# A change to a kernel

A Trainium2 kernel in raw Bass. Each change is traced through the code before it is run; then its result is given, and at the end why.

## The inputs

From the reference program:

~~~python
kernel_name = 'mk_conv_attn_hybrid_d2_conv_nhwc768_r2_c5be90'
~~~

The reference program's inputs, by name, type and shape:

~~~text
x: float32 [4, 32, 32, 384]
L0_conv_in_proj_w: float32 [384, 384]
L0_conv_conv_w: float32 [192, 1, 3, 3]
L0_conv_conv_b: float32 [192]
L0_conv_x_proj_w: float32 [4, 56, 192]
L0_conv_dt_projs_w: float32 [4, 192, 24]
L0_conv_dt_projs_b: float32 [4, 192]
L0_conv_A_logs: float32 [768, 16]
L0_conv_Ds: float32 [768]
L0_conv_out_norm_g: float32 [192]
L0_conv_out_norm_b: float32 [192]
L0_conv_out_proj_w: float32 [384, 192]
L1_attn_w_qkv: float32 [384, 1152]
L1_attn_b_qkv: float32 [1152]
L1_attn_w_proj: float32 [384, 384]
L1_attn_b_proj: float32 [384]
L1_ffn_router_w: float32 [384, 8]
L1_ffn_w1: float32 [8, 384, 1536]
L1_ffn_b1: float32 [8, 1536]
L1_ffn_w2: float32 [8, 1536, 384]
L1_ffn_b2: float32 [8, 384]
~~~

## The kernel

This version passes the check below. Parts that the changes do not touch are left out, as marked.

~~~python
from contextlib import ExitStack
import concourse.bass as bass
from concourse import mybir
ALU = mybir.AluOpType
ACT = mybir.ActivationFunctionType
AX = mybir.AxisListType
F32 = mybir.dt.float32
BF16 = mybir.dt.bfloat16
U32 = mybir.dt.uint32
B, HW, C, DI, N, R, K = 4, 32, 384, 192, 16, 24, 4
S = HW * HW
T = B * S
P = 128
CT = C // P
H2 = P // 2
J = DI // H2
NP = B // 2
NQ = NP * 2 * J
OJ = 2 * J
PART = 3
DR = 2 * R
SR = 2 * N
BR = PART * SR
UN = 2 * N
HALF = S // 2
DELTA_AT = (9, 11, 12)
POOL_AT = 12
DT_AT = 4
ACT_AT = (5, 6, 7, 8, 10)
RING = 4
HRING = 8
LAG = 4
ON_POOL = (2, 5, 8, 11, 14)
LEAD = 3
AHEAD = 4
PADW = HW + 2
TAPS, PE_TAPS = 9, 5
NT = T // P
TB = S // P
NH = 12
HD = C // NH
E, M = 8, 1536
MT = M // P
CAP = T // E
CPT = CAP // P
GRP = 32
A_LOG_MAX = 84.0
DROPPED = 100000.0
CW = C + 2
TURN_AT = 1
class Count:
    def __init__(self, eng, sem):
        self.eng, self.sem, self.base, self.n, self.loop, self.per = eng, sem, 0, 0, None, 0
    def enter(self, i, per):
        self.base, self.n, self.loop, self.per = self.base + self.n, 0, i, per
    def leave(self, trips):
        assert self.n == self.per, (self.n, self.per)
        self.base, self.n, self.loop = self.base + self.per * trips, 0, None
    def step(self, ins):
        ins.then_inc(self.sem, 1)
        self.n += 1
        v = self.base + self.n
        return v if self.loop is None else self.loop * self.per + v
    def link(self, ins):
        self.eng.wait_ge(self.sem, self.step(ins))
def pool_units(u):
    return u // N * len(ON_POOL) + sum(n in ON_POOL for n in range(u % N))
POOL_UNITS = [u for u in range(UN) if u % N in ON_POOL]
VEC_UNITS = UN - len(POOL_UNITS)
def fed(slot, before=UN):
    return sum(u % HRING == slot for u in POOL_UNITS if u < before)
class Region:
    def __init__(self, arena, start, end):
        self.arena, self.at, self.end = arena, start, end
    def take(self, *dims, dtype=F32, rows=P):
        n = 1
        for d in dims:
            n *= d
        cols = n // 2 if dtype == BF16 else n
        assert self.at + cols <= self.end, (self.at, cols, self.end)
        v = self.arena[0:rows, self.at:self.at + cols]
        self.at += cols
        if dtype != F32:
            v = v.bitcast(dtype)
        if len(dims) > 1:
            names = [f"d{i}" for i in range(len(dims))]
            v = v.rearrange(f"p ({' '.join(names)}) -> p {' '.join(names)}", **dict(zip(names[1:], dims[1:])))
        return v
def hybrid_block_kernel(nc, a, out):
    with ExitStack() as ctx:
        def sem(name):
            return ctx.enter_context(nc.semaphore(name))
        bc_dram = nc.dram_tensor("bc_parts", (2 * NP, BR, 2, 2, S), BF16, kind="Internal").ap()
        b_dram = nc.dram_tensor("b_rows", (2 * NP, 2, SR, S), F32, kind="Internal").ap()
        z_dram = nc.dram_tensor("z_scratch", (NP, P, J, S), F32, kind="Internal").ap()
        slot_in = nc.dram_tensor("slot_in", (E * CAP, CW), F32, kind="Internal").ap()
        tok_dram = nc.dram_tensor("tokens", (T, C), F32, kind="Internal").ap()
        COLS = 53200
        arena = ctx.enter_context(nc.sbuf_tensor("arena", [P, COLS], F32))
        ALWAYS = 3700
        XY = ALWAYS + NQ * S
        BCD = XY + 12 * S
        always = Region(arena, 0, ALWAYS)
        ident, ones = always.take(P), always.take(P)
        eps_col = always.take(1)
# ... lines 106 to 113 left out
        xy = Region(arena, ALWAYS, XY).take(NQ, S)
        rb = Region(arena, XY, BCD)
        bc = rb.take(2, 2, 2, S, dtype=BF16)
        dts = rb.take(2 * NP, 2, S)
        ra = Region(arena, XY, BCD)
        xt = ra.take(2, CT, S)
        w_in, conv_w = ra.take(CT, 2, J, P), ra.take(J, TAPS)
        gn_sel, gn_back = ra.take(CT, GRP), ra.take(CT, P)
        bst, mv, chan = ra.take(2, CT, 2, 6), ra.take(2, CT, 2), ra.take(2, CT, 2)
        gst, gaff, caff = ra.take(2, 4), ra.take(2, 2), ra.take(2, CT, 2)
        rw = Region(arena, BCD, COLS - CPT * CW)
        z_sb, xpad, conv_diag = rw.take(J, S), rw.take(J, PADW, PADW), rw.take(J, PE_TAPS, P)
        tap_sum = rw.take(2, S)
        xproj_w = rw.take(K, J, P)
        parts = rw.take(2, PART, S, dtype=BF16)
        rest = rw.take(2, S)
        rows = rw.take(2, S)
        blank = Region(arena, COLS - CPT * CW, COLS).take(CPT, CW)
        rs = Region(arena, BCD, COLS - CPT * CW)
        t_abs, t_w = rs.take(S), rs.take(S)
        dlt, dux, decay = rs.take(2, S), rs.take(2, S), rs.take(RING, S)
        hst, c_sb = rs.take(HRING, S), rs.take(RING, S)
        wdt_cur = rs.take(2, P)
        tok = Region(arena, XY, BCD).take(NT, C)
        R4 = XY + NT * C
        r4 = Region(arena, R4, COLS - CPT * CW)
        w_out, mean_w = r4.take(J, C), r4.take(P)
# ... lines 141 to 172 left out
        ps = ctx.enter_context(nc.psum_tensor("ps", [P, 8, 512], F32))
        def pair_of_banks(b):
            return ps[:, b:b + 2, :].rearrange("p b c -> p (b c)")
        SLOT3 = [pair_of_banks(b) for b in (0, 2, 4)]
        B_PS = [pair_of_banks(0), pair_of_banks(2)]
        C_PS, Y_PS = pair_of_banks(4), pair_of_banks(6)
        OP_PAIR, OP_BACK, OP_SEEN = (2, 4, 6, 4), (8, 4, 8, 4), 8
        def op_bank(i, r):
            return OP_PAIR[i] + r
# ... lines 182 to 185 left out
        a_cut, a_exp, setup = sem("a_clamped"), sem("a_exp"), sem("dve_setup")
        chan_ok, grp_ok, gaff_ok, caff_ok, xn_ok = (sem(n) for n in ("channel_stats", "group_sums", "group_affine", "channel_affine", "xn_ready"))
        ip_ok, ev_free, xh_ok, xT_ok = sem("slot_filled"), sem("slot_free"), sem("xh_padded"), sem("x_by_columns")
        xp_ok, hi_ok, mid_ok, split_ok, dts_ok = (sem(n) for n in ("xproj_filled", "split_hi", "split_mid", "split_steps", "dt_rows_copied"))
        conv_ok = sem("taps_added")
        bc_st, bc_ld = [sem("bc_stored0"), sem("bc_stored1")], sem("bc_loaded")
        rows_ok, rows_st, in_ok = sem("rows_copied"), [sem("rows_stored0"), sem("rows_stored1")], sem("input_on_pool")
        b_ld = [sem(f"b_row{i}") for i in range(HRING)]
        wdt_ok, dt_ok, dtev_ok, lost_ok, ln_ok = (sem(n) for n in ("dt_weights", "dt_filled", "dt_evacuated", "lost_part", "ln_ready"))
        d_ok, du_ok, pd_ok = sem("delta_ready"), sem("delta_x_ready"), sem("delta_uncorrected")
        u_ok, w_ok = sem("u_ready"), sem("w_ready")
        b_ok, c_ok, c_free, dec_ok = (sem(n) for n in ("b_spread", "c_spread", "c_copied", "decay_ready"))
        p1_ok, sc_ok, p2_ok, ya_ok, yev_ok = (sem(n) for n in ("input_ready", "scanned", "readout_ready", "y_added", "y_evacuated"))
# ... lines 199 to 216 left out
        CONSTS = [
# ... lines 218 to 222 left out
        LD_C = 16 * len(CONSTS)
        PLACED = 16 * 2 * PART
        block = ctx.enter_context(nc.Block())
        def settled(eng):
            eng.sem_inc(passed, 1)
        @block.sync
        def _(sp):
# ... lines 230 to 236 left out
            for e in range(E):
                sp.dma_start(slot_in[e * CAP:(e + 1) * CAP].rearrange("(p i) c -> p (i c)", i=CPT), blank.rearrange("p i c -> p (i c)")).then_inc(zero_st, 16)
            def store_z(p):
                for r in range(2):
                    sp.wait_ge(ev_free, 3 + p * 9 + (3 * r + 3))
                    lo = H2 * (1 - r)
                    sp.dma_start(z_dram[p, H2 * r:H2 * r + H2], z_sb[lo:lo + H2]).then_inc(z_st[r], 16)
# ... lines 244 to 248 left out
            store_z(NP - 1)
            def load_bc(po):
                sp.dma_start(bc[0:BR, po % 2], bc_dram[po]).then_inc(bc_ld, 16)
            for p in range(NP):
                for k in range(K):
                    o, dr = k % 2, k // 2
                    sp.wait_ge(split_ok, p * (2 * K) + (4 + 2 * k + 2))
                    for part in range(PART):
                        for m in range(2):
                            sp.dma_start(bc_dram[p * 2 + o, part * SR:part * SR + SR, dr, m],
                                         parts[H2 + m * SR:H2 + m * SR + SR, k % 2, part]).then_inc(bc_st[k % 2], 16)
                    sp.wait_ge(rows_ok, p * K + (k + 1))
                    sp.dma_start(b_dram[p * 2 + o, dr], rows[H2:H2 + SR, k % 2]).then_inc(rows_st[k % 2], 16)
                if p == 0:
                    for o in range(2):
                        sp.wait_ge(bc_st[o], 1 + K // 2 * PLACED)
                    load_bc(0)
                    load_bc(1)
            def b_row(q, u):
                dr, n = divmod(u, N)
                sp.wait_ge(ya_ok, q * UN + u + 1)
                for im in range(2):
                    sp.dma_start(hst[H2 * im:H2 * im + H2, u % HRING],
                                 b_dram[q // J, dr, im * N + n].partition_broadcast(H2)).then_inc(b_ld[u % HRING], 16)
            for k in range(2):
                sp.wait_ge(z_st[k], 1 + 16 * NP)
                sp.wait_ge(bc_st[k], 1 + K * NP // 2 * PLACED)
                sp.wait_ge(rows_st[k], 1 + K * NP // 2 * 16)
            for U in range(NQ * UN):
                if U % UN in POOL_UNITS:
                    b_row(U // UN, U % UN)
# ... lines 280 to 288 left out
            sp.dma_start(z4, z_dram[0, :, :, 0:HALF]).then_inc(ld_z, 16)
            sp.dma_start(tok, a["x_tok"]).then_inc(ld_t, 16)
            sp.wait_ge(zero_st, 16 * E)
            for dst, name in ((w_kv, "w_kv"), (w_qT, "w_qT"), (w_p, "w_p"), (bkv, "b_kv"), (head_mask, "head_mask"),
                              (rt_w, "router_w"), (bproj[0:1], "b_proj"), (rank8, "rank"), (tri, "tri")):
                sp.dma_start(dst, a[name]).then_inc(ld5, 16)
            with nc.sync.Fori(1, 2 * NP) as c:
                sp.wait_ge(yg_ok, 1 + c * J)
                sp.dma_start(z4, z_dram[c // 2, :, :, bass.ts(c % 2, HALF)]).then_inc(ld_z, 16)
            sp.wait_ge(ta_ok, OP_SEEN + NT)
            w1_v = a["w1"].rearrange("e (t p) m -> e p t m", p=P)
            w2_v = a["w2"].rearrange("e (t p) c -> e p t c", p=P)
# ... lines 301 to 315 left out
            def slots_in(e):
                sp.wait_ge(xt_ok, e * CT)
                sp.wait_ge(meta_ok, e)
                sp.dma_start(xe, slot_in_v[e]).then_inc(ld_xe, 16)
            slots_in(1)
            with nc.sync.Fori(0, E // 2 - 1) as g:
                for s in range(2):
                    e = g * 2 + s
                    sp.wait_ge(og_ok, 1 + e * CPT + CPT)
                    sp.dma_start(w1[s], w1_v[g * 2 + (s + 2)]).then_inc(ld_w[s], 16)
                    sp.dma_start(w2[s], w2_v[g * 2 + (s + 2)]).then_inc(ld_w[s], 16)
                    slots_in(g * 2 + (s + 2))
            sp.wait_ge(out_st, 16 * B)
            sp.wait_ge(yo_st, 16 * NT)
        @block.gpsimd
        def _(pool):
            pool.memset(xpad, 0.0).then_inc(pool_set, 1)
            pool.memset(eps_col, 1e-5).then_inc(pool_set, 1)
            pool.memset(blank[:, :, 0:C], 0.0).then_inc(pool_set, 1)
            pool.memset(blank[:, :, C:CW], DROPPED).then_inc(pool_set, 1)
            nc.gpsimd.iota(token, [[P, NT]], base=0, channel_multiplier=1).then_inc(token_ok, 1)
            pool.sem_inc(p2_ok, RING)
            pool.sem_inc(x2s_ok, 2)
            with nc.gpsimd.Fori(0, NP) as p:
                for j in range(J):
                    pool.wait_ge(ev_free, 3 + p * 9 + (6 + j + 1))
                    nc.gpsimd.tensor_copy(xy[:, p * OJ + (J + j), :].rearrange("p (w h) -> p w h", h=HW),
                                          xy[:, p * OJ + j, :].rearrange("p (h w) -> p w h", w=HW)).then_inc(xT_ok, 1)
            def delta_x(q, dr):
                pool.wait_ge(d_ok, q * 2 + (dr + 1))
                nc.gpsimd.tensor_tensor(dux[:, dr], dlt[:, dr], xy[:, q, :], ALU.mult).then_inc(du_ok, 1)
            def make_input(q, u):
                dr, slot = u // N, u % HRING
                pool.wait_ge(du_ok, q * 2 + (dr + 1))
                pool.wait_ge(b_ld[slot], q * (32 * fed(slot)) + 32 * (fed(slot, u) + 1))
                nc.gpsimd.tensor_tensor(hst[:, slot], hst[:, slot], dux[:, dr], ALU.mult).then_inc(in_ok, 1)
            def read_outs(q, last):
                for u in range(UN):
                    dr, n = divmod(u, N)
                    U = q * UN + u
                    if u + LEAD < UN:
                        if u + LEAD in POOL_UNITS:
                            make_input(q, u + LEAD)
                    elif not last and u + LEAD - UN in POOL_UNITS:
                        make_input(q + 1, u + LEAD - UN)
                    pool.wait_ge(sc_ok, U + 3)
                    pool.wait_ge(c_free, U + 2)
                    nc.gpsimd.tensor_tensor(hst[:, u % HRING], hst[:, u % HRING], c_sb[:, u % RING], ALU.mult).then_inc(p2_ok, 1)
                    if n == POOL_AT and not (last and dr):
                        delta_x(q + dr, 1 - dr)
            pool.wait_ge(xT_ok, NP * J)
            delta_x(0, 0)
            for u in range(LEAD):
                if u in POOL_UNITS:
# ... lines 370 to 373 left out
            with nc.gpsimd.Fori(0, B) as b:
                for i in range(TB):
                    pool.wait_ge(x2_ok, b * TB + (i + 1))
                    nc.gpsimd.tensor_copy(x2[:, b * TB + i, 0:C], x2_cur[:, i]).then_inc(x2s_ok, 1)
            pool.wait_ge(idx_ok, 1)
            pool.wait_ge(zero_st, 16 * E)
            pool.wait_ge(x2s_ok, 2 + NT)
            for i in range(NT):
                pool.indirect_dma_start(out=slot_in, out_offset=bass.IndirectOffsetOnAxis(ap=slot_s[:, i:i + 1], axis=0),
                                        in_=x2[:, i, :], in_offset=None, bounds_check=E * CAP - 1,
                                        oob_is_err=False).then_inc(scat, 16)
            def residuals(e, s):
                pool.wait_ge(meta_ok, e + 1)
                for i in range(CPT):
                    pool.indirect_dma_start(out=res[:, i, :], out_offset=None, in_=tok_dram,
                                            in_offset=bass.IndirectOffsetOnAxis(ap=from_row[:, s, i:i + 1], axis=0),
                                            bounds_check=T - 1, oob_is_err=False).then_inc(res_ld, 16)
            def rows_out(e, s):
                for i in range(CPT):
                    pool.wait_ge(fin_ok, e * CPT + (i + 1))
                    pool.indirect_dma_start(out=out, out_offset=bass.IndirectOffsetOnAxis(ap=to_row[:, s, i:i + 1], axis=0),
                                            in_=yo[:, i, :], in_offset=None, bounds_check=T - 1,
                                            oob_is_err=False).then_inc(yo_st, 16)
            pool.wait_ge(tok_st, 16 * B)
            pool.wait_ge(out_st, 16 * B)
            residuals(0, 0)
            for e in range(E):
# ... lines 401 to 404 left out
        def _(act):
            chain = Count(act, act_c)
            act.sem_inc(ev_free, 3)
            act.sem_inc(dts_ok, 2)
            act.sem_inc(c_free, 1)
            act.sem_inc(tpc_ok, 2)
            for s in (t2c_ok, lgc_ok, og_ok):
# ... lines 412 to 416 left out
            with nc.scalar.Fori(0, NP) as p:
                for r in range(2):
# ... lines 419 to 421 left out
                    for j in range(J):
# ... lines 423 to 425 left out
                        nc.scalar.activation(xpad[lo:lo + H2, j, 1:1 + HW, 1:1 + HW],
                                             SLOT3[n % 3][lo:lo + H2].rearrange("p (h w) -> p h w", w=HW),
                                             ACT.Copy).then_inc(xh_ok, 1)
                        nc.scalar.activation(z_sb[zlo:zlo + H2, j], SLOT3[n % 3][zlo:zlo + H2], ACT.Silu).then_inc(ev_free, 1)
                for j in range(J):
                    act.wait_ge(conv_ok, p * J + (2 + j + 1))
                    settled(act)
                    nc.scalar.activation(xy[:, p * OJ + j, :], SLOT3[j], ACT.Silu, bias=conv_b[:, j:j + 1]).then_inc(ev_free, 1)
            def delta_weights(q, dr):
                nc.scalar.activation(wdt_cur[0:DR, dr], dt_w[0:DR, q % OJ, dr, :], ACT.Copy).then_inc(wdt_ok, 1)
            delta_weights(0, 0)
            with nc.scalar.Fori(0, NP) as p:
                for k in range(K):
                    o, dr = k % 2, k // 2
                    act.wait_ge(xp_ok, p * K + (k + 1))
                    act.wait_ge(bc_st[k % 2], p * (K * PLACED // 2) + (1 + k // 2 * PLACED))
                    act.wait_ge(rows_st[k % 2], p * (K * 16 // 2) + (1 + k // 2 * 16))
                    nc.scalar.activation(rows[H2:H2 + SR, k % 2], SLOT3[k % 2][H2:H2 + SR], ACT.Copy).then_inc(rows_ok, 1)
                    nc.scalar.activation(parts[H2:P, k % 2, 0], SLOT3[k % 2][H2:P], ACT.Copy).then_inc(hi_ok, 1)
                    nc.scalar.activation(dts[0:DR, p * 2 + o, dr, :], SLOT3[k % 2][0:DR], ACT.Copy).then_inc(dts_ok, 1)
                    act.wait_ge(split_ok, p * (2 * K) + (4 + 2 * k + 1))
                    nc.scalar.activation(parts[H2:P, k % 2, 1], rest[H2:P, k % 2], ACT.Copy).then_inc(mid_ok, 1)
            u_made = [None]
            def delta_parts(q, dr, step):
# ... lines 450 to 460 left out
                elif step == 2:
                    act.wait_ge(act_c, u_made[0])
                    nc.scalar.activation(dux[:, dr], t_abs, ACT.Exp, scale=-1.0).then_inc(u_ok, 1)
                elif step == 3:
                    act.wait_ge(u_ok, jq + 1)
                    nc.scalar.activation(t_w, dux[:, dr], ACT.Identity, bias=ones[:, 0:1]).then_inc(w_ok, 1)
                else:
                    act.wait_ge(lost_ok, jq + 1)
                    nc.scalar.activation(t_w, t_w, ACT.Ln).then_inc(ln_ok, 1)
            def units(q, first, last):
                for u in range(UN):
                    dr, n = divmod(u, N)
                    U = q * UN + u
                    if n == 0:
                        act.wait_ge(d_ok, q * 2 + (dr + 1))
                    kept = 2 if n in ON_POOL else RING
                    dst = B_PS[u % 2] if n in ON_POOL else decay[:, u % RING]
                    if not (first and u < kept):
                        act.wait_ge(sc_ok, U + (3 - kept))
                        settled(act)
                    nc.scalar.activation(dst, dlt[:, dr], ACT.Exp,
                                         scale=a_neg[:, q % OJ, dr, n:n + 1]).then_inc(dec_ok, 1)
                    if n == ACT_AT[0] and not (last and dr):
                        delta_parts(q + dr, 1 - dr, 0)
                    act.wait_ge(c_ok, U + 1)
                    act.wait_ge(p2_ok, U + 1)
                    nc.scalar.activation(c_sb[:, u % RING], C_PS, ACT.Copy).then_inc(c_free, 1)
                    if not (last and dr):
                        nq, nd = q + dr, 1 - dr
                        if n == 1:
                            delta_weights(nq, nd)
                        if n in ACT_AT[1:]:
                            delta_parts(nq, nd, ACT_AT.index(n))
# ... lines 494 to 496 left out
            for step in range(len(ACT_AT)):
                delta_parts(0, 0, step)
            act.wait_ge(split_ok, 4 + 2 * K * NP)
            for k in range(2):
                act.wait_ge(bc_st[k], 1 + K * NP // 2 * PLACED)
                act.wait_ge(rows_st[k], 1 + K * NP // 2 * 16)
            act.wait_ge(setup, 2)
            units(0, True, False)
            PER = 2
# ... lines 506 to 523 left out
            def turned(b, i):
                act.wait_ge(tp_ok, b * TB + (2 + i + 1))
                act.wait_ge(at_ok, 1 + b * TB)
                nc.scalar.activation(xnT[:, :, i * P:(i + 1) * P],
                                     ps[:, i % 2, 0:C].rearrange("p (t c) -> p t c", t=CT), ACT.Copy).then_inc(tpc_ok, 1)
            def x2_turned(b, i, bank):
                act.wait_ge(t2_ok, b * TB + (i + 2))
                act.wait_ge(lg_ok, b * TB + (i + 1))
                nc.scalar.activation(x2T[:, i % 2], ps[:, bank, 0:C].rearrange("p (t c) -> p t c", t=CT),
                                     ACT.Copy).then_inc(t2c_ok, 1)
            def logits_out(b):
                act.wait_ge(lg_ok, b * TB + (2 + TB))
                settled(act)
                nc.scalar.activation(logit[:, bass.ts(b, TB), :], ps[:, 7, C:C + TB * E].rearrange("p (i e) -> p i e", e=E),
                                     ACT.Copy).then_inc(lgc_ok, 1)
# ... lines 539 to 569 left out
            def slots_turned(e, s):
                for t in range(CT):
                    act.wait_ge(xt_ok, e * CT + (t + 1))
                    nc.scalar.activation(xeT[:, s, t], ps[:, t, :], ACT.Copy).then_inc(xtc_ok, 1)
# ... lines 574 to 597 left out
        def _(pe):
# ... lines 599 to 638 left out
            with nc.tensor.Fori(0, NP) as p:
                for k in range(K):
                    o = k % 2
                    pe.wait_ge(split_ok, p * (2 * K) + (2 * k + 1))
                    pe.wait_ge(dts_ok, p * K + (k + 1))
                    for h in range(2):
                        for j in range(J):
                            mm = pe.matmul(SLOT3[k % 2][:, h * 512:(h + 1) * 512], xproj_w[:, k, j],
                                           xy[:, p * OJ + (o * J + j), h * 512:(h + 1) * 512],
                                           start=(j == 0), stop=(j == J - 1))
                    mm.then_inc(xp_ok, 1)
            def spread(q, u, m, dst):
                dr, n = divmod(u, N)
                for h in range(2):
                    mm = pe.matmul(dst[:, h * 512:(h + 1) * 512], sel_lhs[0:BR, n],
                                   bc[0:BR, q % OJ // J, dr, m, h * 512:(h + 1) * 512], start=True, stop=True)
                return mm
            def delta_product(q, dr):
                pe.wait_ge(wdt_ok, q * 2 + (dr + 1))
                for h in range(2):
                    mm = pe.matmul(C_PS[:, h * 512:(h + 1) * 512], wdt_cur[0:DR, dr],
                                   dts[0:DR, q // J, dr, h * 512:(h + 1) * 512], start=True, stop=True)
                mm.then_inc(dt_ok, 1)
            def add_y(q, u):
                if u == 0 and not (isinstance(q, int) and q == 0):
                    pe.wait_ge(yev_ok, q)
                pe.wait_ge(p2_ok, q * UN + (u + 1 + RING))
                for h in range(2):
                    mm = pe.matmul(Y_PS[:, h * 512:(h + 1) * 512], ident, hst[:, u % HRING, h * 512:(h + 1) * 512],
                                   start=(u == 0), stop=(u == UN - 1))
                mm.then_inc(ya_ok, 1)
            def add_trailing_y(q, u, first):
                if u >= LAG:
                    add_y(q, u - LAG)
                elif not first:
                    add_y(q - 1, UN - LAG + u)
            def tile_steps(q, first, last):
                if not first and not last:
                    pe.wait_ge(bc_ld, 16 * (q // J + 1))
                for u in range(UN):
                    dr, n = divmod(u, N)
                    U = q * UN + u
                    if n not in ON_POOL:
                        pe.wait_ge(sc_ok, U + 1)
                        spread(q, u, 0, B_PS[u % 2]).then_inc(b_ok, 1)
                    after_dt = n == DT_AT + 1 and not (last and dr)
                    if after_dt:
                        add_trailing_y(q, u, first)
                        pe.wait_ge(dtev_ok, q * 2 + (dr + 2))
                    pe.wait_ge(c_free, U + 1)
                    spread(q, u, 1, C_PS).then_inc(c_ok, 1)
                    if not after_dt:
                        add_trailing_y(q, u, first)
                    if n == DT_AT and not (last and dr):
                        pe.wait_ge(c_free, U + 2)
                        delta_product(q + dr, 1 - dr)
            pe.wait_ge(dts_ok, 2 + 1)
            delta_product(0, 0)
            pe.wait_ge(split_ok, 4 + 2 * K * NP)
            pe.wait_ge(dts_ok, 2 + K * NP)
            pe.wait_ge(bc_ld, 16 * 2)
            pe.wait_ge(dtev_ok, 1)
            tile_steps(0, True, False)
            with nc.tensor.Fori(1, NQ - 1) as q:
# ... lines 703 to 707 left out
            def mean_sums(c):
                pe.wait_ge(yt_ok, c * J + J)
                for j in range(J):
                    mm = pe.matmul(ps[:, 0, :], mean_w, yt[:, j], start=(j == 0), stop=(j == J - 1))
                mm.then_inc(mean_ok, 1)
            def square_sums(c):
                pe.wait_ge(sq_ok, c * J + J)
                for j in range(J):
                    mm = pe.matmul(ps[:, 1, :], mean_w, ysq[:, j], start=(j == 0), stop=(j == J - 1))
                mm.then_inc(var_ok, 1)
            def out_proj(c, i):
                if i == 0:
                    pe.wait_ge(yg_ok, 1 + c * J + J)
                for r in range(2):
                    pe.wait_ge(ta_ok, c * 8 + (OP_SEEN + 2 * i + r + 1 - OP_BACK[i]))
                for j in range(J):
                    for r in range(2):
                        lo, hi = H2 * r, H2 * r + H2
                        mm = pe.matmul(ps[:, op_bank(i, r), 0:C], yg[lo:hi, j, i * P:(i + 1) * P], w_out[lo:hi, j],
                                       start=(j == 0), stop=(j == J - 1))
                        if j == J - 1:
                            mm.then_inc(op_ok, 1)
            def gated_steps(c, last):
                out_proj(c, 0)
                out_proj(c, 1)
                if not last:
                    mean_sums(c + 1)
                out_proj(c, 2)
                if not last:
                    square_sums(c + 1)
                out_proj(c, 3)
# ... lines 739 to 745 left out
            def turn(b, i):
                pe.wait_ge(xn5_ok, b * TB + (i + 1))
                pe.wait_ge(tpc_ok, b * TB + (i + 1))
                for t in range(CT):
                    mm = pe.transpose(ps[:, i % 2, t * P:(t + 1) * P], xn5[:, i % 2, t * P:(t + 1) * P], ident)
                mm.then_inc(tp_ok, 1)
            def add_gram(b, i):
                if i == 0:
                    pe.wait_ge(ta2_ok, 1 + b * TB)
                for t in range(CT):
                    mm = pe.matmul(ps[:, 2 + t, 0:C + 1], xn5[:, i % 2, t * P:(t + 1) * P], xn5[:, i % 2],
                                   start=(i == 0), stop=(i == TB - 1))
                mm.then_inc(gr_ok, 1)
            def turn_x2(b, i, bank):
                if i == 0:
                    pe.wait_ge(lgc_ok, 1 + b)
                pe.wait_ge(x2_ok, b * TB + (i + 1))
                for t in range(CT):
                    mm = pe.transpose(ps[:, bank, t * P:(t + 1) * P], x2_cur[:, i, t * P:(t + 1) * P], ident)
                mm.then_inc(t2_ok, 1)
            def logits(b, i):
                pe.wait_ge(t2c_ok, 1 + b * TB + (i + 1))
                for t in range(CT):
                    mm = pe.matmul(ps[:, 7, C + i * E:C + (i + 1) * E], x2T[:, i % 2, t], rt_w[:, t],
                                   start=(t == 0), stop=(t == CT - 1))
                mm.then_inc(lg_ok, 1)
            def router_step(b, s):
                if s >= 1:
                    logits(b, s - 1)
                if s < TB:
                    turn_x2(b, s, 7)
# ... lines 777 to 833 left out
            def turn_slots(e):
                pe.wait_ge(ld_xe, e * 16 + 16)
                for t in range(CT):
                    for i in range(CPT):
                        mm = pe.transpose(ps[:, t, i * P:(i + 1) * P], xe[:, i, t * P:(t + 1) * P], ident)
                    mm.then_inc(xt_ok, 1)
# ... lines 840 to 870 left out
        def _(dve):
# ... lines 872 to 930 left out
            with nc.vector.Fori(0, NP) as p:
                for k in range(K):
# ... lines 933 to 937 left out
                    nc.vector.tensor_tensor(parts[H2:P, k % 2, 2], rest[H2:P, k % 2], parts[H2:P, k % 2, 1],
                                            ALU.subtract).then_inc(split_ok, 1)
            def delta(q, dr, step):
                jq = q * 2 + dr
# ... lines 942 to 952 left out
            def evacuate_y(q):
                dve.wait_ge(ya_ok, q * UN + (UN + HRING))
                dve.wait_ge(du_ok, q * 2 + 2)
                nc.vector.scalar_tensor_tensor(out=xy[:, q, :], in0=xy[:, q, :], scalar=d_sum[:, q % OJ, :], in1=Y_PS,
                                               op0=ALU.mult, op1=ALU.add).then_inc(yev_ok, 1)
            def scans(q, first, last):
                for u in range(UN):
                    dr, n = divmod(u, N)
                    U = q * UN + u
# ... lines 962 to 964 left out
                        evacuate_y(q - 1)
                    h, slot = hst[:, u % HRING], B_PS[u % 2]
                    if n in ON_POOL:
                        f, x = slot, h
                        dve.wait_ge(in_ok, q * len(POOL_UNITS) + (pool_units(u) + 1))
                        dve.wait_ge(dec_ok, U + 1)
                    else:
                        f, x = decay[:, u % RING], slot
                        seen = q * VEC_UNITS + (u - pool_units(u) + 1)
                        dve.wait_ge(b_ok, seen)
                        nc.vector.tensor_tensor(x, x, dux[:, dr], ALU.mult).then_inc(p1_ok, 1)
                        dve.wait_ge(p1_ok, seen)
                        dve.wait_ge(dec_ok, U + 1)
                        dve.wait_ge(ya_ok, U + 1)
                    if dr:
                        h, f, x = h[:, ::-1], f[:, ::-1], x[:, ::-1]
                    nc.vector.tensor_tensor_scan(h, f, x, 0.0, ALU.mult, ALU.add).then_inc(sc_ok, 1)
                    if n in DELTA_AT and not (last and dr):
                        delta(q + dr, 1 - dr, DELTA_AT.index(n))
# ... lines 984 to 991 left out
            def add_orders(c):
                p, h = c // 2, c % 2
                dve.wait_ge(yg_ok, 1 + c * J)
                for j in range(J):
                    nc.vector.tensor_tensor(yt[:, j].rearrange("p (h w) -> p h w", w=HW),
                                            xy[:, p * OJ + j, :].rearrange("p (h w) -> p h w", w=HW)[:, bass.ts(h, HW // 2), :],
                                            xy[:, p * OJ + (J + j), :].rearrange("p (w h) -> p h w", h=HW)[:, bass.ts(h, HW // 2), :],
                                            ALU.add).then_inc(yt_ok, 1)
            def centre(c):
                dve.wait_ge(mean_ok, c + 1)
                for j in range(J):
                    nc.vector.tensor_tensor(yt[:, j], yt[:, j], ps[:, 0, :], ALU.subtract).then_inc(yc_ok, 1)
            def scale_down(c):
                dve.wait_ge(std_ok, c + 1)
                chain.link(nc.vector.reciprocal(rst4, rst4))
                for j in range(J):
                    nc.vector.tensor_tensor(yt[:, j], yt[:, j], rst4, ALU.mult).then_inc(yn_ok, 1)
            def gate_y(c):
                dve.wait_ge(ld_z, c * 16 + 16)
                dve.wait_ge(op_ok, 1 + c * 8)
                for j in range(J):
                    dve.wait_ge(af_ok, c * J + (j + 1))
                    nc.vector.tensor_tensor(yg[:, j], yt[:, j], z4[:, j], ALU.mult).then_inc(yg_ok, 1)
# ... lines 1015 to 1036 left out
            def gated_steps(c, last):
                if not last:
                    add_orders(c + 1)
                add_tokens(c, range(2))
                if not last:
                    centre(c + 1)
                add_tokens(c, range(2, 3))
                if not last:
                    scale_down(c + 1)
                    gate_y(c + 1)
                add_tokens(c, range(3, 4))
# ... lines 1048 to 1061 left out
            def attend(b, g):
                for i in range(4 * g, 4 * g + 4):
                    dve.wait_ge(at_ok, 1 + b * TB + (i + 1))
                    row = tok[:, b * TB + i, :]
                    nc.vector.tensor_tensor(row, row, ps[:, 3 + i % 2, 0:C], ALU.add).then_inc(ta2_ok, 1)
            def stats(b, g):
                dve.wait_ge(ta2_ok, 1 + b * TB + (4 * g + 4))
                settled(dve)
                for i in range(4 * g, 4 * g + 4):
                    ins = nc.vector.bn_stats(bst5[:, i], tok[:, b * TB + i, :])
                chain.link(ins)
                settled(dve)
                for i in range(4 * g, 4 * g + 4):
                    ins = nc.vector.bn_aggr(mv5[:, i], bst5[:, i])
                ins.then_inc(tvar_ok, 1)
            def normalise(b, g):
                dve.wait_ge(tstd_ok, b * 2 + (g + 2))
                chain.link(nc.vector.reciprocal(rstd5[:, 4 * g:4 * g + 4], rstd5[:, 4 * g:4 * g + 4]))
                dve.wait_ge(t2_ok, 1 + b * TB)
                dve.wait_ge(x2s_ok, 2 + b * TB)
                for i in range(4 * g, 4 * g + 4):
                    nc.vector.tensor_scalar(x2_cur[:, i], tok[:, b * TB + i, :], mv5[:, i, 0:1], rstd5[:, i],
                                            ALU.subtract, ALU.mult).then_inc(x2_ok, 1)
            chain.link(nc.vector.memset(xn5[:, :, C:C + 1], 1.0))
            def token_norm(b, i):
                dve.wait_ge(gr_ok, b * TB + (i + 1))
                nc.vector.tensor_scalar(xn5[:, i % 2, 0:C], tok[:, b * TB + i, :], tstat[:, b * TB + i, 0:1],
                                        trstd[:, b * TB + i, :], ALU.subtract, ALU.mult).then_inc(xn5_ok, 1)
# ... lines 1090 to 1148 left out
            def owners(e, s):
                dve.wait_ge(ld_xe, e * 16 + 16)
                nc.vector.tensor_copy(to_row[:, s], xe[:, :, C])
                nc.vector.tensor_scalar(from_row[:, s], xe[:, :, C], float(T - 1), None, ALU.min)
                nc.vector.tensor_copy(g_slot[:, s], xe[:, :, C + 1]).then_inc(meta_ok, 1)
# ... lines 1154 to 1176 left out
def _layouts(i):
# ... lines 1178 to 1193 left out
    for im in range(2):
# ... lines 1195 to 1201 left out
    for im in range(2):
# ... lines 1203 to 1209 left out
    rows = lambda v: v.reshape((CT, P) + v.shape[1:]).swapaxes(0, 1)
# ... lines 1211 to 1229 left out
    d["head_mask"] = np.tile((pp[:, None] // HD == pp[None] // HD).astype(f) / np.sqrt(f(HD)), (1, CT))
# ... lines 1231 to 1233 left out
def kernel(**inputs):
# ... lines 1235 to 1240 left out
    for name, v in _layouts({k: np.asarray(v) for k, v in inputs.items()}).items():
# ... lines 1242 to 1244 left out
        aps[name] = nc.dram_tensor(f"in_{name}", v.shape, dt, kind="ExternalInput").ap()
    out = nc.dram_tensor("out_0", (T, C), F32, kind="ExternalOutput").ap()
# ... lines 1247 to 1250 left out
~~~

## The check

Each version is built for the chip and then run in the instruction-level simulator with its race detector on. The run must end, and the outputs must be finite and agree with the reference within bounds. A version can fail by a data race, a semaphore race, a deadlock, NaN or inf, wrong values, a read of memory that it has not written, or a refusal by the build. The simulator fills memory that was never written with NaN and refuses most reads of bytes that still belong to an earlier tile. The race detector takes semaphore waits and drains, with what follows from them, as order. Queue order serves between TensorE's matmuls and transposes, except in the row-tile case below; on another engine it does not order a compute instruction's write after an earlier compute instruction's read, whatever the distance. It also counts as data races, when nothing orders them, two engines on one PSUM bank and 32-partition quadrant, reads included; two matmuls from different row tiles of one tiling mode into one bank and quadrant; and two Pool instructions in which different Q7 cores both read or both write the same 16 partitions, the cores being counted from each operand's start partition. A wait on an engine's compute instruction covers its earlier compute instructions. Most reads of SBUF or PSUM bytes last written under another tensor's name are refused, padding included.

## Change 1, to the kernel above

~~~diff
--- before.py
+++ after.py
@@ -29,10 +29,10 @@
 ACT_AT = (5, 6, 7, 8, 10)
 RING = 4
 HRING = 8
-LAG = 4
-ON_POOL = (2, 5, 8, 11, 14)
-LEAD = 3
-AHEAD = 4
+LAG = 5
+ON_POOL = (1, 4, 6, 9, 12, 14)
+LEAD = 4
+XRING = 4
 PADW = HW + 2
 TAPS, PE_TAPS = 9, 5
 NT = T // P
@@ -67,8 +67,7 @@
     return u // N * len(ON_POOL) + sum(n in ON_POOL for n in range(u % N))
 POOL_UNITS = [u for u in range(UN) if u % N in ON_POOL]
 VEC_UNITS = UN - len(POOL_UNITS)
-def fed(slot, before=UN):
-    return sum(u % HRING == slot for u in POOL_UNITS if u < before)
+assert len(POOL_UNITS) % XRING == 0
 class Region:
     def __init__(self, arena, start, end):
         self.arena, self.at, self.end = arena, start, end
@@ -91,6 +90,7 @@
         def sem(name):
             return ctx.enter_context(nc.semaphore(name))
         bc_dram = nc.dram_tensor("bc_parts", (2 * NP, BR, 2, 2, S), BF16, kind="Internal").ap()
+        dt_dram = nc.dram_tensor("dt_rows", (2 * NP, 2, DR, S), F32, kind="Internal").ap()
         b_dram = nc.dram_tensor("b_rows", (2 * NP, 2, SR, S), F32, kind="Internal").ap()
         z_dram = nc.dram_tensor("z_scratch", (NP, P, J, S), F32, kind="Internal").ap()
         slot_in = nc.dram_tensor("slot_in", (E * CAP, CW), F32, kind="Internal").ap()
@@ -99,7 +99,8 @@
         arena = ctx.enter_context(nc.sbuf_tensor("arena", [P, COLS], F32))
         ALWAYS = 3700
         XY = ALWAYS + NQ * S
-        BCD = XY + 12 * S
+        BCD = XY + 8 * S
+        PRO = XY + 12 * S
         always = Region(arena, 0, ALWAYS)
         ident, ones = always.take(P), always.take(P)
         eps_col = always.take(1)
@@ -114,14 +115,14 @@
         xy = Region(arena, ALWAYS, XY).take(NQ, S)
         rb = Region(arena, XY, BCD)
         bc = rb.take(2, 2, 2, S, dtype=BF16)
-        dts = rb.take(2 * NP, 2, S)
-        ra = Region(arena, XY, BCD)
+        dts = rb.take(2, 2, S)
+        ra = Region(arena, XY, PRO)
         xt = ra.take(2, CT, S)
         w_in, conv_w = ra.take(CT, 2, J, P), ra.take(J, TAPS)
         gn_sel, gn_back = ra.take(CT, GRP), ra.take(CT, P)
         bst, mv, chan = ra.take(2, CT, 2, 6), ra.take(2, CT, 2), ra.take(2, CT, 2)
         gst, gaff, caff = ra.take(2, 4), ra.take(2, 2), ra.take(2, CT, 2)
-        rw = Region(arena, BCD, COLS - CPT * CW)
+        rw = Region(arena, PRO, COLS - CPT * CW)
         z_sb, xpad, conv_diag = rw.take(J, S), rw.take(J, PADW, PADW), rw.take(J, PE_TAPS, P)
         tap_sum = rw.take(2, S)
         xproj_w = rw.take(K, J, P)
@@ -132,9 +133,9 @@
         rs = Region(arena, BCD, COLS - CPT * CW)
         t_abs, t_w = rs.take(S), rs.take(S)
         dlt, dux, decay = rs.take(2, S), rs.take(2, S), rs.take(RING, S)
-        hst, c_sb = rs.take(HRING, S), rs.take(RING, S)
+        hst, c_sb, xin = rs.take(HRING, S), rs.take(RING, S), rs.take(XRING, S)
         wdt_cur = rs.take(2, P)
-        tok = Region(arena, XY, BCD).take(NT, C)
+        tok = Region(arena, XY, XY + NT * C).take(NT, C)
         R4 = XY + NT * C
         r4 = Region(arena, R4, COLS - CPT * CW)
         w_out, mean_w = r4.take(J, C), r4.take(P)
@@ -186,11 +187,11 @@
         a_cut, a_exp, setup = sem("a_clamped"), sem("a_exp"), sem("dve_setup")
         chan_ok, grp_ok, gaff_ok, caff_ok, xn_ok = (sem(n) for n in ("channel_stats", "group_sums", "group_affine", "channel_affine", "xn_ready"))
         ip_ok, ev_free, xh_ok, xT_ok = sem("slot_filled"), sem("slot_free"), sem("xh_padded"), sem("x_by_columns")
-        xp_ok, hi_ok, mid_ok, split_ok, dts_ok = (sem(n) for n in ("xproj_filled", "split_hi", "split_mid", "split_steps", "dt_rows_copied"))
+        xp_ok, hi_ok, mid_ok, split_ok = (sem(n) for n in ("xproj_filled", "split_hi", "split_mid", "split_steps"))
         conv_ok = sem("taps_added")
         bc_st, bc_ld = [sem("bc_stored0"), sem("bc_stored1")], sem("bc_loaded")
         rows_ok, rows_st, in_ok = sem("rows_copied"), [sem("rows_stored0"), sem("rows_stored1")], sem("input_on_pool")
-        b_ld = [sem(f"b_row{i}") for i in range(HRING)]
+        b_ld = [sem(f"b_row{i}") for i in range(XRING)]
         wdt_ok, dt_ok, dtev_ok, lost_ok, ln_ok = (sem(n) for n in ("dt_weights", "dt_filled", "dt_evacuated", "lost_part", "ln_ready"))
         d_ok, du_ok, pd_ok = sem("delta_ready"), sem("delta_x_ready"), sem("delta_uncorrected")
         u_ok, w_ok = sem("u_ready"), sem("w_ready")
@@ -249,6 +250,7 @@
             store_z(NP - 1)
             def load_bc(po):
                 sp.dma_start(bc[0:BR, po % 2], bc_dram[po]).then_inc(bc_ld, 16)
+                sp.dma_start(dts[0:DR, po % 2], dt_dram[po].rearrange("d r s -> r d s")).then_inc(bc_ld, 16)
             for p in range(NP):
                 for k in range(K):
                     o, dr = k % 2, k // 2
@@ -257,23 +259,28 @@
                         for m in range(2):
                             sp.dma_start(bc_dram[p * 2 + o, part * SR:part * SR + SR, dr, m],
                                          parts[H2 + m * SR:H2 + m * SR + SR, k % 2, part]).then_inc(bc_st[k % 2], 16)
-                    sp.wait_ge(rows_ok, p * K + (k + 1))
+                    sp.wait_ge(rows_ok, 2 + p * K + (k + 1))
                     sp.dma_start(b_dram[p * 2 + o, dr], rows[H2:H2 + SR, k % 2]).then_inc(rows_st[k % 2], 16)
+                    sp.dma_start(dt_dram[p * 2 + o, dr], rows[0:DR, k % 2]).then_inc(rows_st[k % 2], 16)
                 if p == 0:
                     for o in range(2):
                         sp.wait_ge(bc_st[o], 1 + K // 2 * PLACED)
+                        sp.wait_ge(rows_st[o], 1 + K // 2 * 32)
                     load_bc(0)
                     load_bc(1)
             def b_row(q, u):
                 dr, n = divmod(u, N)
-                sp.wait_ge(ya_ok, q * UN + u + 1)
+                x = q * len(POOL_UNITS) + pool_units(u)
+                if x >= XRING:
+                    old_q, old = divmod(x - XRING, len(POOL_UNITS))
+                    sp.wait_ge(sc_ok, old_q * UN + POOL_UNITS[old] + 3)
                 for im in range(2):
-                    sp.dma_start(hst[H2 * im:H2 * im + H2, u % HRING],
-                                 b_dram[q // J, dr, im * N + n].partition_broadcast(H2)).then_inc(b_ld[u % HRING], 16)
+                    sp.dma_start(xin[H2 * im:H2 * im + H2, x % XRING],
+                                 b_dram[q // J, dr, im * N + n].partition_broadcast(H2)).then_inc(b_ld[x % XRING], 16)
             for k in range(2):
                 sp.wait_ge(z_st[k], 1 + 16 * NP)
                 sp.wait_ge(bc_st[k], 1 + K * NP // 2 * PLACED)
-                sp.wait_ge(rows_st[k], 1 + K * NP // 2 * 16)
+                sp.wait_ge(rows_st[k], 1 + K * NP // 2 * 32)
             for U in range(NQ * UN):
                 if U % UN in POOL_UNITS:
                     b_row(U // UN, U % UN)
@@ -345,22 +352,24 @@
                 pool.wait_ge(d_ok, q * 2 + (dr + 1))
                 nc.gpsimd.tensor_tensor(dux[:, dr], dlt[:, dr], xy[:, q, :], ALU.mult).then_inc(du_ok, 1)
             def make_input(q, u):
-                dr, slot = u // N, u % HRING
+                dr, x = u // N, pool_units(u)
                 pool.wait_ge(du_ok, q * 2 + (dr + 1))
-                pool.wait_ge(b_ld[slot], q * (32 * fed(slot)) + 32 * (fed(slot, u) + 1))
-                nc.gpsimd.tensor_tensor(hst[:, slot], hst[:, slot], dux[:, dr], ALU.mult).then_inc(in_ok, 1)
+                pool.wait_ge(b_ld[x % XRING], q * (32 * len(POOL_UNITS) // XRING) + 32 * (x // XRING + 1))
+                nc.gpsimd.tensor_tensor(xin[:, x % XRING], xin[:, x % XRING], dux[:, dr], ALU.mult).then_inc(in_ok, 1)
             def read_outs(q, last):
-                for u in range(UN):
+                for u in range(0, UN, 2):
                     dr, n = divmod(u, N)
                     U = q * UN + u
-                    if u + LEAD < UN:
-                        if u + LEAD in POOL_UNITS:
-                            make_input(q, u + LEAD)
-                    elif not last and u + LEAD - UN in POOL_UNITS:
-                        make_input(q + 1, u + LEAD - UN)
-                    pool.wait_ge(sc_ok, U + 3)
-                    pool.wait_ge(c_free, U + 2)
-                    nc.gpsimd.tensor_tensor(hst[:, u % HRING], hst[:, u % HRING], c_sb[:, u % RING], ALU.mult).then_inc(p2_ok, 1)
+                    for ahead in (u + LEAD, u + LEAD + 1):
+                        if ahead < UN:
+                            if ahead in POOL_UNITS:
+                                make_input(q, ahead)
+                        elif not last and ahead - UN in POOL_UNITS:
+                            make_input(q + 1, ahead - UN)
+                    pool.wait_ge(sc_ok, U + 4)
+                    pool.wait_ge(c_free, U + 3)
+                    h, c = u % HRING, u % RING
+                    nc.gpsimd.tensor_tensor(hst[:, h:h + 2], hst[:, h:h + 2], c_sb[:, c:c + 2], ALU.mult).then_inc(p2_ok, 2)
                     if n == POOL_AT and not (last and dr):
                         delta_x(q + dr, 1 - dr)
             pool.wait_ge(xT_ok, NP * J)
@@ -405,7 +414,7 @@
         def _(act):
             chain = Count(act, act_c)
             act.sem_inc(ev_free, 3)
-            act.sem_inc(dts_ok, 2)
+            act.sem_inc(rows_ok, 2)
             act.sem_inc(c_free, 1)
             act.sem_inc(tpc_ok, 2)
             for s in (t2c_ok, lgc_ok, og_ok):
@@ -439,10 +448,9 @@
                     o, dr = k % 2, k // 2
                     act.wait_ge(xp_ok, p * K + (k + 1))
                     act.wait_ge(bc_st[k % 2], p * (K * PLACED // 2) + (1 + k // 2 * PLACED))
-                    act.wait_ge(rows_st[k % 2], p * (K * 16 // 2) + (1 + k // 2 * 16))
-                    nc.scalar.activation(rows[H2:H2 + SR, k % 2], SLOT3[k % 2][H2:H2 + SR], ACT.Copy).then_inc(rows_ok, 1)
+                    act.wait_ge(rows_st[k % 2], p * (K * 32 // 2) + (1 + k // 2 * 32))
+                    nc.scalar.activation(rows[0:H2 + SR, k % 2], SLOT3[k % 2][0:H2 + SR], ACT.Copy).then_inc(rows_ok, 1)
                     nc.scalar.activation(parts[H2:P, k % 2, 0], SLOT3[k % 2][H2:P], ACT.Copy).then_inc(hi_ok, 1)
-                    nc.scalar.activation(dts[0:DR, p * 2 + o, dr, :], SLOT3[k % 2][0:DR], ACT.Copy).then_inc(dts_ok, 1)
                     act.wait_ge(split_ok, p * (2 * K) + (4 + 2 * k + 1))
                     nc.scalar.activation(parts[H2:P, k % 2, 1], rest[H2:P, k % 2], ACT.Copy).then_inc(mid_ok, 1)
             u_made = [None]
@@ -499,7 +507,7 @@
             act.wait_ge(split_ok, 4 + 2 * K * NP)
             for k in range(2):
                 act.wait_ge(bc_st[k], 1 + K * NP // 2 * PLACED)
-                act.wait_ge(rows_st[k], 1 + K * NP // 2 * 16)
+                act.wait_ge(rows_st[k], 1 + K * NP // 2 * 32)
             act.wait_ge(setup, 2)
             units(0, True, False)
             PER = 2
@@ -640,7 +648,7 @@
                 for k in range(K):
                     o = k % 2
                     pe.wait_ge(split_ok, p * (2 * K) + (2 * k + 1))
-                    pe.wait_ge(dts_ok, p * K + (k + 1))
+                    pe.wait_ge(rows_ok, p * K + (k + 1))
                     for h in range(2):
                         for j in range(J):
                             mm = pe.matmul(SLOT3[k % 2][:, h * 512:(h + 1) * 512], xproj_w[:, k, j],
@@ -657,7 +665,7 @@
                 pe.wait_ge(wdt_ok, q * 2 + (dr + 1))
                 for h in range(2):
                     mm = pe.matmul(C_PS[:, h * 512:(h + 1) * 512], wdt_cur[0:DR, dr],
-                                   dts[0:DR, q // J, dr, h * 512:(h + 1) * 512], start=True, stop=True)
+                                   dts[0:DR, q % OJ // J, dr, h * 512:(h + 1) * 512], start=True, stop=True)
                 mm.then_inc(dt_ok, 1)
             def add_y(q, u):
                 if u == 0 and not (isinstance(q, int) and q == 0):
@@ -674,7 +682,7 @@
                     add_y(q - 1, UN - LAG + u)
             def tile_steps(q, first, last):
                 if not first and not last:
-                    pe.wait_ge(bc_ld, 16 * (q // J + 1))
+                    pe.wait_ge(bc_ld, 32 * ((q + 1) // J + 1))
                 for u in range(UN):
                     dr, n = divmod(u, N)
                     U = q * UN + u
@@ -692,11 +700,11 @@
                     if n == DT_AT and not (last and dr):
                         pe.wait_ge(c_free, U + 2)
                         delta_product(q + dr, 1 - dr)
-            pe.wait_ge(dts_ok, 2 + 1)
+            pe.wait_ge(rows_ok, 2 + K * NP)
+            pe.wait_ge(bc_ld, 2 * 32)
             delta_product(0, 0)
             pe.wait_ge(split_ok, 4 + 2 * K * NP)
-            pe.wait_ge(dts_ok, 2 + K * NP)
-            pe.wait_ge(bc_ld, 16 * 2)
+            pe.wait_ge(rows_ok, 2 + K * NP)
             pe.wait_ge(dtev_ok, 1)
             tile_steps(0, True, False)
             with nc.tensor.Fori(1, NQ - 1) as q:
@@ -965,7 +973,7 @@
                         evacuate_y(q - 1)
                     h, slot = hst[:, u % HRING], B_PS[u % 2]
                     if n in ON_POOL:
-                        f, x = slot, h
+                        f, x = slot, xin[:, pool_units(u) % XRING]
                         dve.wait_ge(in_ok, q * len(POOL_UNITS) + (pool_units(u) + 1))
                         dve.wait_ge(dec_ok, U + 1)
                     else:
@@ -975,7 +983,7 @@
                         nc.vector.tensor_tensor(x, x, dux[:, dr], ALU.mult).then_inc(p1_ok, 1)
                         dve.wait_ge(p1_ok, seen)
                         dve.wait_ge(dec_ok, U + 1)
-                        dve.wait_ge(ya_ok, U + 1)
+                    dve.wait_ge(ya_ok, U + 1)
                     if dr:
                         h, f, x = h[:, ::-1], f[:, ::-1], x[:, ::-1]
                     nc.vector.tensor_tensor_scan(h, f, x, 0.0, ALU.mult, ALU.add).then_inc(sc_ok, 1)
~~~

### Trace

1. The hunks, in order.
 - Constants: LAG 4→5, ON_POOL becomes (1, 4, 6, 9, 12, 14), LEAD 3→4, XRING = 4 is new, AHEAD and `fed` go, and an assert on `len(POOL_UNITS) % XRING` is added. POOL_AT, DELTA_AT, DT_AT and ACT_AT are not in the diff.
 - DRAM: `dt_dram` is new. Arena: BCD moves to XY + 8*S, PRO is new, `dts` shrinks to two slots, `xin` (XRING slots) is added, and `tok` and `rw` have new bounds.
 - Semaphores: `dts_ok` goes and `rows_ok` takes its role with base 2; `b_ld` has XRING entries.
 - SP: `load_bc` makes two DMAs on `bc_ld`, dt rows go to DRAM on `rows_st` (32 per k), and `b_row` fills `xin`.
 - Pool: `make_input` works on `xin`; `read_outs` steps by two units and increments `p2_ok` by 2.
 - ACT: one copy of rows 0..H2+SR replaces two. PE: waits on `rows_ok` and `bc_ld`, and `dts` is indexed by `q % OJ // J`. DVE: a Pool unit scans from `xin`, and the `ya_ok` wait covers all units.

2. Sizes: J = 192 // 64 = 3, NP = 2, OJ = 6, NQ = 12, UN = 32. POOL_UNITS = 1, 4, 6, 9, 12, 14, 17, 20, 22, 25, 28, 30, which is 12; 12 % 4 = 0, so the assert holds. VEC_UNITS = 20.

3. Space. `rb`: bc is 2*2*2*S bf16 = 4S columns, and dts is 2*2*S = 4S; 8S fills XY..BCD exactly. `rs` begins 4S lower and gains 4S for `xin`, so its end does not move. `ra` and `rw` keep their old bounds under the name PRO. `tok` needs 32*384 = 12288 columns = 12S, as before. These sums close.

4. Do the `rs` buffers, now starting at XY + 8S, overlay `ra` and disturb the projection phase? `ra` holds xt, w_in and the statistics tiles, used in the norm and in-projection. First writers in the low 4S are `t_abs`, `t_w` and `dlt`, which ACT and DVE write after `dt_ok`. PE gives `dt_ok` only after `pe.wait_ge(rows_ok, 2 + K * NP)`, hence after every projection of the pairs. That closes it for the printed writers; some lines of `delta` and `delta_parts` are left out.

5. `dts` through DRAM. Rows 0..DR-1 are written by `rows[0:H2 + SR, k % 2]`, stored to `dt_dram` on `rows_st`, and loaded after `sp.wait_ge(rows_st[o], 1 + K // 2 * 32)` = 65. Base 1 plus two k's per parity times 32 is 65, so both directions are stored. PE waits `bc_ld` ≥ 64 before `delta_product(0, 0)`: two loads of two DMAs each, 64 in all, so nothing partial can meet it. In the loop the wait is 32*((q+1)//3+1): q = 2 gives 64, q = 5 gives 96, q = 8 gives 128, the total of four loads. The reload's own guard lies in left-out SP lines and is not judged.

6. `rows_ok` base 2: PE waits p*4 + k + 1, so k = 2 needs 3, the copy of k = 0. Does `rows_ok` cover all ACT reads of the PSUM slot, though `parts` is copied after `rows`? PE also waits `split_ok` ≥ 2k+1 with base 4; for k = 2 that is 5, the first split step of k = 0. That step evidently subtracts the high part, so it follows `hi_ok`; the DVE lines showing this are left out.

7. Paired read-outs. `sc_ok` has base 2 and `c_free` base 1: U+4 covers the scan of U+1, U+3 its C copy. With u even, the slots u%8, +1 and u%4, +1 do not wrap. `p2_ok` from base 4 rises by 2. ACT's `p2_ok` ≥ U+1 needs unit U-4; for even U the pair is (U-4, U-3), whose scans and copies lie behind ACT. PE at u adds u-5; for an even index the pair is (u-5, u-4), also behind. No cycle there. The Trainium skill states that compute semaphores increment by 1; whether the builder refuses 2 is not stated, so it remains an open risk.

8. `hst` slots: the scan of U overwrites slot U%8 after `dve.wait_ge(ya_ok, U + 1)`, which with base 8 covers `add_y` of U-8. PE issues that at step U-3, so the order is there without a cycle.

9. `xin` ring: `b_row` for Pool index x waits for the scan of index x-4 (`sc_ok` = U_old + 3). For x = 4 (unit 12) that is unit 1, `sc_ok` ≥ 4. Per tile each slot receives 12/4 = 3 fills of 32; `make_input` waits q*96 + 32*(x//4+1). The counts agree.

10. Pool's order across the direction change. In `read_outs` the loop makes inputs for u+4 and u+5 first, then waits and multiplies, and only then runs `if n == POOL_AT and not (last and dr): delta_x(q + dr, 1 - dr)`. Trips at q = 0: u = 0 makes unit 4; u = 2 makes 6; u = 4 makes 9; u = 8 makes 12; u = 10 makes 14. At u = 12 the candidates are 16 and 17. Unit 17 has 17 % 16 = 1, which is in ON_POOL, so `make_input(0, 17)` is issued with dr = 1.

11. That call begins with `pool.wait_ge(du_ok, q * 2 + (dr + 1))` = 2. Who raises `du_ok`? The printed increment is the one in `delta_x`. `delta_x(0, 0)` before the loop brings it to 1. The next is `delta_x(0, 1)`, issued in iteration n = 12 at its end, after this very wait. Could an initial increment of `du_ok` hide it? `evacuate_y(q)` uses `du_ok` ≥ q*2+2 to overwrite `xy[:, q]` after both `delta_x` reads, which sets the base at 0. The remaining Pool lines of the loop show no earlier call.

12. Did the earlier order meet the same wait? With LEAD = 3 the first unit of direction 1 on Pool was 18, made at u = 15, after `delta_x` at u = 12. With the changed set and lead, it is made at u = 12, before it. POOL_AT stays 12.

13. Can any other engine free it? Pool stands on its queue at `du_ok` ≥ 2 and cannot reach the `delta_x` behind it. Read-outs 12 and 13 never run, so `p2_ok` stops at 4 + 12 = 16. ACT's C copy of unit 16 needs 17 and stops; PE's `add_y` of 12 needs 17 and stops; DVE's scans stop soon after. The same pattern recurs at u = 28, where unit 33 - 32 = 1 of tile q+1 needs the `delta_x(q + 1, 0)` issued later in that iteration.

14. Weighing: the Pool self-wait in tile 0 is met on every schedule, before any output is written. The increment by 2 at build is only a possible refusal. A race ahead of this point was not found in the printed lines. The forecast is that the run hangs with Pool waiting for its own later `delta_x`.

Verdict before the run: it deadlocks (chance of passing: 3 in 100).

### Result

The version deadlocked.

~~~text
DeadlockException: Deadlock detected!
simulate(): machine quiescent with 41 timeline(s) still parked — deadlock:
  core 0 I-1885: parked on SemWait { wait: SyncWait { sync_type: semaphore, id: 153, ant_name: Some("readout_ready"), wait_mode: sem_ge_imm, wait_value: Some(17), wait_reg: None }, receive_overhead_ns: 8 }
  core 0 I-225: parked on SemWait { wait: SyncWait { sync_type: semaphore, id: 152, ant_name: Some("scanned"), wait_mode: sem_ge_imm, wait_value: Some(20), wait_reg: None }, receive_overhead_ns: 0 }
  core 0 I-4003: parked on SemWait { wait: SyncWait { sync_type: semaphore, id: 149, ant_name: Some("c_copied"), wait_mode: sem_ge_imm, wait_value: Some(18), wait_reg: None }, receive_overhead_ns: 29 }
~~~

## Trying a fix

Steps 10 to 13 found it: `readout_ready` 17 is ACT's copy of unit 16, `c_copied` 18 PE at unit 17, `scanned` 20 SP's fill for unit 28. The list is cut before Pool. `delta_x` must precede iteration 12; `POOL_AT = 10` supplies that in both directions.

~~~diff
--- before.py
+++ after.py
@@ -25,5 +25,5 @@
 HALF = S // 2
 DELTA_AT = (9, 11, 12)
-POOL_AT = 12
+POOL_AT = 10
 DT_AT = 4
 ACT_AT = (5, 6, 7, 8, 10)
~~~

`delta_x` now ends iterations 10 and 26, before units 17 and 33 are made at 12 and 28. Its `d_ok` wait likely needs DVE's delta step at unit 12, whose input Pool made at 8; that scan needs only `ya_ok` 13, and `p2_ok` already stands at 16. So no new cycle is seen. Unseen reload guards and later races, hidden by the hang, remain the main risk; no space total moves. Chance of passing: 80 in 100.

The patched version passed the check.

The run confirms that the hang is gone and that no later race or value error shows, in the simulator only and not on a chip. The patch cures the fault in both directions; Pool now waits `d_ok` before read-outs 12, 13, 28 and 29. Two corrections: "must precede iteration 12": preceding `make_input(0, 17)` suffices. "needs only `ya_ok` 13": that scan also waits `in_ok` 5 and `dec_ok` 13. Which delta step raises `d_ok` was a guess at left-out lines.

## Why change 1 failed

The rule comes from the code: Pool issues in order, so it cannot pass a wait whose only increment it issues later. In the first kernel the look-ahead entered direction 1 only at u = 15, after the trip that calls `delta_x`, which protected these lines. A chip would hang too: the wait is unsatisfiable, which the Trainium skill's page "Debugging Trainium Hangs" lists as a cause.

The trace in hindsight. The forecast was right. Steps 10 and 11 decided it. Step 13 is false on PE: "PE's `add_y` of 12 needs 17 and stops". The figure 17 is right, but PE does not reach it: at unit 17 `spread` of C comes first and waits `c_free` ≥ 18, while base 1 plus copies 0 to 15 gives 17. Step 1 is loose where it gives `tok` and `rw` new bounds: only the names change, since `tok` still ends and `rw` still starts at XY + 12*S, as step 3 finds. Step 7's doubt over an increment by 2 is settled for the build and simulator, since the patched version keeps it. Steps 4 and 6 rested partly on left-out lines of `delta`, `delta_parts` and the splits; the patched version keeps those layouts and passes. No second fault showed.

To carry over. When a look-ahead distance, the set of units it serves or the trip that calls the producer changes, find the first unit beyond each phase change. Where the increment that its wait needs is issued on the same queue as the wait, check that it comes earlier there.
